# A change to a kernel

A Trainium2 kernel in raw Bass. Each change is traced through the code before it is run; then its result is given, and at the end why.

## The inputs

From the reference program:

~~~python
kernel_name = 'mk_adaln_ffn_d1_seqx_r2_6c5863'
_drawn_inputs = setup_inputs
def setup_inputs(seed: int=0):
    np.random.seed(seed)
    _w = jnp.asarray
    def _rec_inputs():
        import jax
        import jax.numpy as jnp
        _rk = jax.random.key(seed)
        x = -0.000125 + 0.9999 * jax.random.normal(jax.random.fold_in(_rk, 1), (8, 512, 2048), jnp.float32)
        _lenS = 512 - jax.random.randint(jax.random.fold_in(_rk, 7), (8,), 0, max(1, 512 // 4) + 1, jnp.int32)
        _lenS2 = 512 - jax.random.randint(jax.random.fold_in(_rk, 8), (8,), 0, max(1, 512 // 4) + 1, jnp.int32)
        itok_B_3_7 = jax.random.randint(jax.random.fold_in(_rk, 11), (8,), 3, 8, jnp.int32)
        return (x, itok_B_3_7)
    x, itok_B_3_7 = _rec_inputs()
    def _L0_cond_setup():
        import jax, jax.numpy as jnp
        import numpy as np
        RANK = 16
        ALPHA = 16.0
        SCALING = ALPHA / RANK
        N_ADAPTERS = 8
        IN_F = 2048
        OUT_F = 2048
        BATCH = 4
        SEQ = 1024
        key = jax.random.key(seed)
        kx, ka, kb, ki = jax.random.split(key, 4)
        x = jax.random.normal(kx, (BATCH, SEQ, IN_F), dtype=jnp.float32)
        A = jax.random.normal(ka, (N_ADAPTERS, OUT_F, RANK), dtype=jnp.float32) * 0.02
        B = jax.random.normal(kb, (N_ADAPTERS, RANK, IN_F), dtype=jnp.float32) * 0.02
        adapter_ids = jax.random.randint(ki, (BATCH,), 0, N_ADAPTERS, dtype=jnp.int32)
        return {'x': x, 'A': A, 'B': B, 'adapter_ids': adapter_ids}
    _L0_cond_all = _L0_cond_setup()
    _L0_cond_in = {k: v for k, v in _L0_cond_all.items() if k in ('A', 'B')}
    del _L0_cond_all
    def _L0_ffn_setup():
        import jax, jax.numpy as jnp
        import numpy as np
        import math
        B, S, IN, OUT = (4, 1024, 2048, 2048)
        E, R, K = (8, 64, 128)
        SCALE = 64.0 / 64.0
        MULTIPLIER = 1.0
        key = jax.random.key(seed)
        ks = jax.random.split(key, 6)
        return {'x': jax.random.normal(ks[0], (B, S, IN), jnp.float32), 'W_org': jax.random.normal(ks[1], (OUT, IN), jnp.float32) * 0.02, 'lora_down': jax.random.normal(ks[2], (E, IN, R), jnp.float32) * 0.02, 'lora_up': jax.random.normal(ks[3], (E, R, OUT), jnp.float32) * 0.02, 'lora_keys': jax.random.normal(ks[4], (E, K), jnp.float32), 'Wq': jax.random.normal(ks[5], (K, IN), jnp.float32) * 0.02}
    _L0_ffn_all = _L0_ffn_setup()
    _L0_ffn_in = {k: v for k, v in _L0_ffn_all.items() if k in ('W_org', 'lora_down', 'lora_up', 'lora_keys', 'Wq')}
    del _L0_ffn_all
    return {'x': x, 'itok_B_3_7': itok_B_3_7, 'L0_cond_A': _L0_cond_in['A'], 'L0_cond_B': _L0_cond_in['B'], 'L0_ffn_W_org': _L0_ffn_in['W_org'], 'L0_ffn_lora_down': _L0_ffn_in['lora_down'], 'L0_ffn_lora_up': _L0_ffn_in['lora_up'], 'L0_ffn_lora_keys': _L0_ffn_in['lora_keys'], 'L0_ffn_Wq': _L0_ffn_in['Wq']}
def setup_inputs(seed=0):
    import zlib
    import numpy as np
    out = dict(_drawn_inputs(seed))
    spreads = {}
    factors = {'L0_ffn_lora_down': 8.0, 'L0_ffn_lora_up': 8.0, 'L0_ffn_lora_keys': 8.0, 'L0_ffn_Wq': 8.0}
    for name, (base, spread) in spreads.items():
        noise = np.random.default_rng([zlib.crc32(name.encode()), seed]).standard_normal(out[name].shape)
        drawn = base * np.exp(spread * noise) if base else spread * noise
        out[name] = jnp.asarray(drawn.astype(out[name].dtype))
    for name, factor in factors.items():
        out[name] = (out[name] * factor).astype(out[name].dtype)
    return out
~~~

## The kernel

This version passes the check below. Lines that stand in the diff are not repeated here, as marked.

~~~python
import concourse.bass as bass
from concourse import mybir
from contextlib import ExitStack
F32 = mybir.dt.float32
F32R = mybir.dt.float32r
BF16 = mybir.dt.bfloat16
ALU = mybir.AluOpType
ACT = mybir.ActivationFunctionType
AX = mybir.AxisListType
P = 128
PRODUCTS = ((0, 0), (0, 1), (1, 0), (0, 2), (2, 0), (1, 1), (1, 2), (2, 1))
def lora_ffn(nc, x, ids, a_tab, b_tab, w_cat, up, keys_t, ident, sel_x, sel_m, y):
    NB, _, _, S = x.shape
    C = x.shape[2]
    R = a_tab.shape[3]
    O = up.shape[2]
    ER = w_cat.shape[2] - O - P
    KE = ER // P
    E = keys_t.shape[1]
    K = keys_t.shape[0]
    NA = a_tab.shape[0]
    PAIRS = NB // 2
    OJ = O // S
    CW = w_cat.shape[2]
    WCH = 2
    WP = C // WCH
    WRING = 3
    XP = 4
    XC = C // XP
# ... lines 30 to 35 stand in the diff
    ctx = ExitStack()
    with ctx:
        def sb(name, shape, dt):
            return ctx.enter_context(nc.sbuf_tensor(name, shape, dt))
        def pb(name, shape, dt=F32):
            return ctx.enter_context(nc.psum_tensor(name, shape, dt))
        def sem(name):
            return ctx.enter_context(nc.semaphore(name))
        xs = sb("xs", [P, 4 * C * S], F32)
        xv = xs[:, :].rearrange("p (s c t) -> p s c t", s=4, c=C)
        up_sb = sb("up_sb", [P, KE, O], F32)
        pw = sb("pw", [P, PAIRS, S], F32)
# ... lines 48 to 55 stand in the diff
        x_part = [sb(f"x_part{i}", [3 * 32, S], BF16) for i in range(2)]
        x_f = sb("x_f", [64, S], F32)
        x_full, x_rest = x_f[0:R, :], x_f[32:32 + R, :]
        x_slots = [sb(f"x_slots{i}", [P, S], BF16) for i in range(2)]
        m_rest = sb("m_rest", [P, S], F32)
        m_part = [sb(f"m_part{k}", [P, S], BF16) for k in range(3)]
        g_scaled = sb("g_scaled", [P, KE, 2, R], F32)
        selx_sb = sb("selx_sb", [3 * 32, P], BF16)
        selm_sb = sb("selm_sb", [P, 3, 2, P], BF16)
        ident_sb = m_part[0][:, :].bitcast(F32)[:, 0:P]
        wat_sb = m_part[1][:, :].bitcast(F32)[:, 0:NB * R]
        keys_sb = sb("keys_sb", [P, E], F32)
        ka = sb("ka", [R, NB, E], F32)
        ones = sb("ones", [R, P], F32)
        x_sum = [sb(f"x_sum{i}", [R, 1], F32) for i in range(2)]
        sum_wide = [sb(f"sum_wide{i}", [R, P], F32) for i in range(2)]
        smax = sb("smax", [P, 2], F32)
        sdif = sb("sdif", [P, 2, E], F32)
        sexp = sb("sexp", [P, 2, E], F32)
        ssum = sb("ssum", [P, 2], F32)
        srec = sb("srec", [P, 2], F32)
        coef = sdif
        a_raw = xs[:, C * S:C * S + NB * C * R].rearrange("p (b c r) -> p b c r", b=NB, c=C)
        w_ring = xs[:, 2 * C * S:2 * C * S + WRING * WCH * CW].rearrange(
            "p (n c m) -> p n c m", n=WRING, c=WCH)
        bx_ps = [pb(f"bx_ps{i}", [P, S]) for i in range(2)]
        m_ps = pb("m_ps", [P, S])
        sel_ps = [pb(f"sel_ps{i}", [P, S]) for i in range(2)]
        y_ps = [pb(f"y_ps{i}", [P, S]) for i in range(3)]
        NY = len(y_ps)
        p_ps = [y_ps[0], y_ps[1], y_ps[2], sel_ps[0]]
        g_ps, wat_ps = sel_ps[1], m_ps
        const_in = sem("const_in")
        a_in = sem("a_in")
        b_in = [sem(f"b_in{i}") for i in range(2)]
        up_in = sem("up_in")
        w_in = [sem(f"w_in{i}") for i in range(WRING)]
        x_in = [[sem(f"x_in{i}_{k}") for k in range(XP)] for i in range(2)]
        stored = [[sem(f"stored{i}_{k}") for k in range(XP)] for i in range(2)]
        ones_set = sem("ones_set")
        parts_cleared = sem("parts_cleared")
        a_ordered = sem("a_ordered")
        w_used = sem("w_used")
        g_copied = sem("g_copied")
        wat_copied = sem("wat_copied")
        pw_act = sem("pw_act")
        pw_dve = sem("pw_dve")
        gt_mm = sem("gt_mm")
        ka_mm = sem("ka_mm")
        gt_copied = sem("gt_copied")
        ka_copied = sem("ka_copied")
# ... lines 107 to 115 stand in the diff
        wide_done = [sem(f"wide_done{i}") for i in range(2)]
        xr_done = [sem(f"xr_done{i}") for i in range(2)]
        x2_done = [sem(f"x2_done{i}") for i in range(2)]
        x3_done = [sem(f"x3_done{i}") for i in range(2)]
        xsel_mm = [sem(f"xsel_mm{i}") for i in range(2)]
        x_slots_done = [sem(f"x_slots_done{i}") for i in range(2)]
        scores_mm = sem("scores_mm")
        max_done = sem("max_done")
        dif_done = sem("dif_done")
        exp_done = sem("exp_done")
        sum_done = sem("sum_done")
        rec_done = sem("rec_done")
        coef_done = sem("coef_done")
        g_scaled_done = sem("g_scaled_done")
        delta_mm = sem("delta_mm")
        mf_done = sem("mf_done")
        m1_done = sem("m1_done")
        mr_done = sem("mr_done")
        m2_done = sem("m2_done")
        m3_done = sem("m3_done")
        msel_mm = sem("msel_mm")
# ... lines 137 to 142 stand in the diff
        def chunks(pair, i, c, n=1):
            return xs[:, bass.ds((slot_of(pair, i) * C + c) * S, n * S)]
        @block.sync
        def _(sp):
            def load_x(pair, i):
                for k in range(XP):
                    sp.dma_start(chunks(pair, i, k * XC, XC),
                                 x_rows(x, pair, i, k)).then_inc(x_in[i][k], 16)
            def x_rows(t, pair, i, k):
                return t[bass.ds(pair * 2 + i, 1), :, k * XC:(k + 1) * XC, :].rearrange(
                    "b p c t -> (b p) (c t)")
            _, adapter = nc.values_load_multi_w_load_instructions(
                ids[0:1, 0:NB], engines=[mybir.EngineType.SP], min_val=0, max_val=NA - 1)
            for b in range(NB):
                sp.dma_start(a_raw[:, b, :, :].rearrange("p c r -> p (c r)"),
                             a_tab[bass.ds(adapter[b], 1), :, :, :].rearrange("a p c r -> (a p) (c r)")
                             ).then_inc(a_in, 16)
            def load_w(n):
# ... lines 161 to 176 stand in the diff
            for n in range(1, WP):
                if n >= WRING:
                    sp.wait_ge(w_used, n - WRING + 1)
                load_w(n)
            load_x(0, 0)
            sp.wait_ge(a_ordered, XP)
            load_x(0, 1)
# ... lines 184 to 190 stand in the diff
            def store(b, k):
                pair, i = b // 2, b % 2
                sp.wait_ge(y_added, b * C + (k + 1) * XC)
# ... lines 194 to 210 stand in the diff
        @block.tensor
        def _(pe):
            for n in range(WP):
                pe.wait_ge(w_in[n % WRING], 16 * (n // WRING + 1))
                for cc in range(WCH):
                    c = n * WCH + cc
                    if c % XC == 0:
                        pe.wait_ge(a_ordered, c // XC + 1)
                    w = w_ring[:, n % WRING, cc, :]
                    on = dict(start=(c == 0), stop=(c == C - 1))
                    for j in range(OJ):
                        nc.tensor.matmul(p_ps[j][:, :], a_ord[:, c, :], w[:, j * S:(j + 1) * S], **on)
# ... lines 223 to 250 stand in the diff
                mm = nc.tensor.transpose(g_ps[:, k * P:(k + 1) * P], m_rest[:, k * P:(k + 1) * P],
                                         ident_sb)
            mm.then_inc(gt_mm, 1)
            pe.wait_ge(wat_copied, 1)
            for b in range(NB):
# ... lines 256 to 262 stand in the diff
            pe.wait_ge(ka_copied, 1)
            pe.wait_ge(up_in, 16)
            def select_x(pair, i):
                pe.wait_ge(x3_done[i], pair + 1)
                nc.tensor.matmul(sel_ps[i][:, :], selx_sb[:, :], x_part[i][:, :],
                                 start=True, stop=True).then_inc(xsel_mm[i], 1)
            def scores(pair):
                for i in range(2):
                    pe.wait_ge(wide_done[i], pair + 1)
                    mm = nc.tensor.matmul(m_ps[:, i * E:(i + 1) * E], sum_wide[i][:, :],
# ... lines 273 to 288 stand in the diff
                for i in range(2):
                    for j in range(OJ):
                        n = i * OJ + j
                        if n < 2:
                            pe.wait_ge(x_slots_done[n], pair + 1)
                        else:
                            pe.wait_ge(m_slots_done, pair * 2 * OJ + n - 1)
                        for k in range(3):
                            rows = slice(2 * R * j, 2 * R * (j + 1))
                            mm = nc.tensor.matmul(sel_ps[n % 2][:, :], selm_sb[rows, k, i, :],
                                                  m_part[k][rows, :], start=(k == 0), stop=(k == 2))
                        mm.then_inc(msel_mm, 1)
            def update(pair, n):
                i, c = n // C, n % C
                if c % 4 == 0:
                    pe.wait_ge(m_slots_done, pair * 2 * OJ + i * OJ + c // 4 + 1)
                if n >= NY:
# ... lines 306 to 356 stand in the diff
                    act.wait_ge(x3_done[1], pair + 0)
                nc.scalar.copy(x_full, bx_ps[i][0:R, :]).then_inc(xc_done[i], 1)
                act.wait_ge(xf_done[i], pair + 1)
                nc.scalar.activation(x_part[i][0:R, :], x_full, ACT.Copy,
# ... lines 361 to 366 stand in the diff
                act.wait_ge(xsel_mm[i], pair + 1)
                nc.scalar.copy(x_slots[i][:, :], sel_ps[i][:, :]).then_inc(x_slots_done[i], 1)
            def exponentials(pair):
                act.wait_ge(dif_done, pair + 1)
                nc.scalar.activation(sexp[:, :, :], sdif[:, :, :], ACT.Exp,
                                     scale=SCORE_SCALE).then_inc(exp_done, 1)
            def m_to_slots(pair):
                for n in range(2 * OJ):
# ... lines 375 to 423 stand in the diff
        @block.vector
        def _(dve):
            nc.vector.memset(ones[:, :], 1.0).then_inc(ones_set, 1)
            dve.wait_ge(a_in, 16 * NB)
            for k in range(XP):
                cs = slice(k * XC, (k + 1) * XC)
                nc.vector.tensor_copy(a_ord[:, cs, :].rearrange("p c (b r) -> p c b r", b=NB),
                                      a_raw[:, :, cs, :].rearrange("p b c r -> p c b r")).then_inc(a_ordered, 1)
            def b_halves(pair, i):
                dve.wait_ge(b_in[i], pair * 16 + 16)
                raw = b_raw[i][:, :].rearrange("p (q c r) -> p q c r", c=2, r=R)
                high, low = b_split[i][:, :, 0, :, :], b_split[i][:, :, 1, :, :]
                nc.vector.tensor_copy(high, raw).then_inc(b_high_done[i], 1)
# ... lines 437 to 468 stand in the diff
                nc.vector.reciprocal(srec[:, :], ssum[:, :]).then_inc(rec_done, 1)
                dve.wait_ge(rec_done, pair + 1)
                nc.vector.tensor_tensor(coef[:, :, :], sexp[:, :, :], srec[:, :].unsqueeze(2).broadcast_to([P, 2, E]),
                                        ALU.mult).then_inc(coef_done, 1)
                dve.wait_ge(coef_done, pair + 1)
                ce = coef[:, :, :].rearrange("p i (k h) -> p k i h", h=2)
                for h in range(2):
                    rows = slice(h * P // 2, (h + 1) * P // 2)
                    g_in = gt[rows, :, bass.ds(pair * (2 * R), 2 * R)].rearrange("p k (i r) -> p k i r", i=2)
# ... lines 478 to 495 stand in the diff
            def add_update(pair, n):
# ... lines 497 to 561 stand in the diff
    import concourse.bacc as bacc
    from concourse.bass_utils import run_bass_kernel_spmd
    x = np.asarray(inputs["x"])
    ids = np.asarray(inputs["itok_B_3_7"])
    A = np.asarray(inputs["L0_cond_A"])
    B = np.asarray(inputs["L0_cond_B"])
    W = np.asarray(inputs["L0_ffn_W_org"])
    down = np.asarray(inputs["L0_ffn_lora_down"])
    up = np.asarray(inputs["L0_ffn_lora_up"])
    keys = np.asarray(inputs["L0_ffn_lora_keys"])
    Wq = np.asarray(inputs["L0_ffn_Wq"])
    NB, S, D = x.shape
    NA, R = A.shape[0], A.shape[2]
    C = D // P
    E, _, RE = down.shape
    K = Wq.shape[0]
    def by_chunk(t):
        return t.reshape(C, P, -1).transpose(1, 0, 2)
    sel_x = np.zeros((3 * 32, P), ml_dtypes.bfloat16)
    sel_m = np.zeros((P, 3, 2, P), ml_dtypes.bfloat16)
    for s, (mp, xp) in enumerate(PRODUCTS):
        for r in range(R):
            sel_x[xp * 32 + r, s * R + r] = 1
            for i in range(2):
                sel_m[i * R + r::2 * R, mp, i, s * R + r] = 1
    arrays = {
        "x": x.reshape(NB, S, C, P).transpose(0, 3, 2, 1),
        "ids": ids.reshape(1, NB),
        "a_tab": A.reshape(NA, C, P, R).transpose(0, 2, 1, 3),
        "b_tab": B.reshape(NA, R, C, P).transpose(0, 3, 2, 1),
        "w_cat": np.concatenate([by_chunk(W.T), by_chunk(down.transpose(1, 0, 2).reshape(D, E * RE)),
                                 by_chunk(Wq.T)], axis=2),
        "up": up.reshape(E * RE // P, P, D).transpose(1, 0, 2),
        "keys_t": keys.T,
        "ident": np.eye(P, dtype=np.float32),
# ... lines 597 to 603 stand in the diff
        args[name] = nc.dram_tensor(f"in_{name}", arrays[name].shape,
                                    mybir.dt.from_np(arrays[name].dtype), kind="ExternalInput").ap()
    out = nc.dram_tensor("out_y", (NB, P, C, S), F32, kind="ExternalOutput").ap()
    lora_ffn(nc, *args.values(), out)
    r = run_bass_kernel_spmd(nc, [{f"in_{n}": a for n, a in arrays.items()}], core_ids=[0])
    y = r.results[0]["out_y"]
    return y.transpose(0, 3, 2, 1).reshape(NB, S, D)
~~~

## The check

Each version is built for the chip and then run in the instruction-level simulator with its race detector on. The run must end, and the outputs must be finite and agree with the reference within bounds. A version can fail by a data race, a semaphore race, a deadlock, NaN or inf, wrong values, a read of memory that it has not written, or a refusal by the build. The simulator fills memory that was never written with NaN and refuses most reads of bytes that still belong to an earlier tile.

## Change 1, to the kernel above

~~~diff
--- before.py
+++ after.py
@@ -30,6 +30,8 @@
     LAST = PAIRS - 1
     SPLIT = [c for c in range(C) if c % XC != 1]
     NS = len(SPLIT)
+    DEPTH = 4
+    assert NS % DEPTH == 0 and SPLIT[0] == 0 and SPLIT[-1] == C - 1
     SCORE_SCALE = 1.0 / (S * float(K) ** 0.5)
     NPROD = len(PRODUCTS)
     assert NPROD * R == P and 2 * R * OJ == P and E // 2 == KE
@@ -48,8 +50,8 @@
         gt = sb("gt", [P, KE, NB * R], F32)
         b_raw = [sb(f"b_raw{i}", [P, C * R], F32) for i in range(2)]
         b_split = [sb(f"b_split{i}", [P, C // 2, 2, 2, R], F32R) for i in range(2)]
-        x_high = [sb(f"x_high{n}", [P, S], F32R) for n in range(2)]
-        x_low = [sb(f"x_low{n}", [P, S], F32R) for n in range(2)]
+        x_high = [sb(f"x_high{n}", [P, S], F32R) for n in range(DEPTH)]
+        x_low = [sb(f"x_low{n}", [P, S], F32R) for n in range(DEPTH)]
         scratch = sb("scratch", [P, C * P], F32)
         a_ord = scratch[:, :].rearrange("p (c m) -> p c m", c=C)
         m_slots = [scratch[:, i * C * P // 2:(i + 1) * C * P // 2].bitcast(BF16) for i in range(2)]
@@ -107,9 +109,9 @@
         b_high_done = [sem(f"b_high_done{i}") for i in range(2)]
         b_ready = [sem(f"b_ready{i}") for i in range(2)]
         high_done = sem("high_done")
+        low_early = sem("low_early")
         low_done = sem("low_done")
         halves_used = sem("halves_used")
-        bx_done = [sem(f"bx_done{i}") for i in range(2)]
         xc_done = [sem(f"xc_done{i}") for i in range(2)]
         xf_done = [sem(f"xf_done{i}") for i in range(2)]
         x1_done = [sem(f"x1_done{i}") for i in range(2)]
@@ -137,6 +139,9 @@
         m_slots_done = sem("m_slots_done")
         y_mm = sem("y_mm")
         y_added = sem("y_added")
+        EARLY = 3
+        def bx_end(pair, i):
+            return (pair * 2 + i + 1) * NS
         block = ctx.enter_context(nc.Block())
         def slot_of(pair, i):
             return (pair % 2) * 2 + i
@@ -161,16 +166,15 @@
                 sp.dma_start(w_ring[:, n % WRING, :, :].rearrange("p c m -> p (c m)"),
                              w_cat[:, n * WCH:(n + 1) * WCH, :].rearrange("p c m -> p (c m)")
                              ).then_inc(w_in[n % WRING], 16)
-            def load_b(pair, i):
-                if pair > 0:
-                    sp.wait_ge(bx_done[i], pair)
-                b = pair * 2 + i
-                sp.dma_start(b_raw[i][:, :],
+            def load_b(b):
+                if b >= 2:
+                    sp.wait_ge(halves_used, bx_end(b // 2 - 1, b % 2))
+                sp.dma_start(b_raw[b % 2][:, :],
                              b_tab[bass.ds(adapter[b], 1), :, :, :].rearrange("a p c r -> (a p) (c r)")
-                             ).then_inc(b_in[i], 16)
+                             ).then_inc(b_in[b % 2], 16)
             load_w(0)
-            load_b(0, 0)
-            load_b(0, 1)
+            load_b(0)
+            load_b(1)
             for dst, src in ((ident_sb, ident), (keys_sb[:, :], keys_t),
                              (selx_sb[:, :], sel_x), (selm_sb[:, :, :, :], sel_m)):
                 sp.dma_start(dst, src).then_inc(const_in, 16)
@@ -184,7 +188,7 @@
             sp.dma_start(up_sb[:, :, :], up).then_inc(up_in, 16)
             sp.wait_ge(w_used, WP)
             for i in range(2):
-                load_b(1, i)
+                load_b(2 + i)
                 for k in range(XP):
                     sp.wait_ge(x_in[i][k], 16)
                 load_x(1, i)
@@ -194,17 +198,20 @@
                 sp.dma_start(x_rows(y, pair, i, k), chunks(pair, i, k * XC, XC)).then_inc(stored[i][k], 16)
             def reload(b, k):
                 pair, i = b // 2, b % 2
-                if k == 0:
-                    load_b(pair, i)
                 sp.wait_ge(stored[i][k], (pair - 1) * 16)
                 sp.wait_ge(x_in[i][k], pair * 16)
                 sp.dma_start(chunks(pair, i, k * XC, XC),
                              x_rows(x, pair, i, k)).then_inc(x_in[i][k], 16)
             for b in range(NB):
+                ahead = 4 <= b + 3 < NB
+                if ahead:
+                    reload(b + 3, 0)
                 for k in range(XP):
-                    if 4 <= b + 3 < NB:
-                        reload(b + 3, k)
+                    if ahead and k + 1 < XP:
+                        reload(b + 3, k + 1)
                     store(b, k)
+                    if k == 1 and b + 4 < NB:
+                        load_b(b + 4)
             for i in range(2):
                 for k in range(XP):
                     sp.wait_ge(stored[i][k], 16 * PAIRS)
@@ -223,28 +230,30 @@
                     nc.tensor.matmul(g_ps[:, :], a_ord[:, c, :], w[:, O:O + ER], **on)
                     last = nc.tensor.matmul(wat_ps[:, 0:NB * R], w[:, O + ER:CW], a_ord[:, c, :], **on)
                 last.then_inc(w_used, 1)
-            def bx(pair, i, first, end):
-                if first == 0:
+            def bx_chunk(pair, i, c):
+                if c == 0:
                     pe.wait_ge(b_ready[i], pair + 1)
-                for c in range(first * XC, end * XC):
-                    if c in SPLIT:
-                        n = SPLIT.index(c)
-                        pe.wait_ge(low_done, (pair * 2 + i) * NS + n + 1)
-                        b2 = b_split[i][:, :, :, :, :].rearrange("p q h c r -> p (q h c r)")
-                        at = (c // 2 * 4 + c % 2) * R
-                        for half in (x_high, x_low):
-                            mm = nc.tensor.matmul(bx_ps[i][0:48, :], b2[:, at:at + 48], half[n % 2][:, :],
-                                                  start=(c == 0 and half is x_high),
-                                                  stop=(c == C - 1 and half is x_low))
-                        if c < C - 1:
-                            mm.then_inc(halves_used, 1)
+                if c in SPLIT:
+                    n = SPLIT.index(c)
+                    if isinstance(pair, int) and pair * 2 + i < EARLY:
+                        pe.wait_ge(low_early, (pair * 2 + i) * NS + n + 1)
                     else:
-                        pe.wait_ge(x_in[i][c // XC], pair * 16 + 16)
-                        mm = nc.tensor.matmul(bx_ps[i][0:R, :], b_raw[i][:, c * R:(c + 1) * R],
-                                              chunks(pair, i, c), start=False, stop=False)
-                if end == XP:
-                    mm.then_inc(bx_done[i], 1)
-            bx(0, 0, 0, XP)
+                        pe.wait_ge(low_done, (pair * 2 + i - EARLY) * NS + n + 1)
+                    b2 = b_split[i][:, :, :, :, :].rearrange("p q h c r -> p (q h c r)")
+                    at = (c // 2 * 4 + c % 2) * R
+                    for half in (x_high, x_low):
+                        mm = nc.tensor.matmul(bx_ps[i][0:48, :], b2[:, at:at + 48], half[n % DEPTH][:, :],
+                                              start=(c == 0 and half is x_high),
+                                              stop=(c == C - 1 and half is x_low))
+                    mm.then_inc(halves_used, 1)
+                else:
+                    pe.wait_ge(x_in[i][c // XC], pair * 16 + 16)
+                    nc.tensor.matmul(bx_ps[i][0:R, :], b_raw[i][:, c * R:(c + 1) * R],
+                                     chunks(pair, i, c), start=False, stop=False)
+            def bx(pair, i):
+                for c in range(C):
+                    bx_chunk(pair, i, c)
+            bx(0, 0)
             pe.wait_ge(const_in, 16 * 4)
             pe.wait_ge(g_copied, 1)
             for k in range(KE):
@@ -256,7 +265,7 @@
                 mm = nc.tensor.matmul(wat_ps[0:R, b * E:(b + 1) * E], wat_sb[:, b * R:(b + 1) * R],
                                       keys_sb[:, :], start=True, stop=True)
             mm.then_inc(ka_mm, 1)
-            bx(0, 1, 0, XP)
+            bx(0, 1)
             pe.wait_ge(pw_act, 2 * PAIRS)
             pe.wait_ge(pw_dve, 2 * PAIRS)
             pe.wait_ge(gt_copied, 1)
@@ -273,16 +282,15 @@
                                           ka[:, bass.ds(pair * 2 + i, 1), :].rearrange("r b e -> r (b e)"),
                                           start=True, stop=True)
                 mm.then_inc(scores_mm, 1)
-            def delta(pair, first, end):
-                if first == 0:
+            def delta_step(pair, n):
+                k, j = n // OJ, n % OJ
+                if n == 0:
                     pe.wait_ge(g_scaled_done, pair * 2 + 2)
-                for k in range(first, end):
-                    for j in range(OJ):
-                        mm = nc.tensor.matmul(m_ps[2 * R * j:2 * R * (j + 1), :],
-                                              g_scaled[:, k, :, :].rearrange("p i r -> p (i r)"),
-                                              up_sb[:, k, j * S:(j + 1) * S],
-                                              start=(k == 0), stop=(k == KE - 1))
-                if end == KE:
+                mm = nc.tensor.matmul(m_ps[2 * R * j:2 * R * (j + 1), :],
+                                      g_scaled[:, k, :, :].rearrange("p i r -> p (i r)"),
+                                      up_sb[:, k, j * S:(j + 1) * S],
+                                      start=(k == 0), stop=(k == KE - 1))
+                if n == KE * OJ - 1:
                     mm.then_inc(delta_mm, 1)
             def select_m(pair):
                 pe.wait_ge(m3_done, pair + 1)
@@ -306,51 +314,58 @@
                     pe.wait_ge(y_added, pair * 2 * C + n - NY + 1)
                 nc.tensor.matmul(y_ps[n % NY][:, :], m_slots[i][:, c * P:(c + 1) * P],
                                  x_slots[i][:, :], start=True, stop=True).then_inc(y_mm, 1)
-            def batch_updates(pair, i, between):
-                for k in range(C // 4):
-                    for n in range(4):
-                        update(pair, i * C + k * 4 + n)
-                    between(k)
-            def next_bx(pair):
-                return lambda k: bx(pair, 1, k - 1, k) if k else None
             def step(pair, more):
-                batch_updates(pair, 0, next_bx(pair + 1))
-                bx(pair + 1, 1, XP - 1, XP)
+                for n in range(C):
+                    update(pair, n)
+                    bx_chunk(pair + 1, 1, n)
+                for n in range(C, C + 4):
+                    update(pair, n)
                 select_x(pair + 1, 0)
                 scores(pair + 1)
-                batch_updates(pair, 1, lambda k: delta(pair + 1, k - 1, k) if k else None)
-                delta(pair + 1, KE - 1, KE)
+                for n in range(4):
+                    update(pair, C + 4 + n)
+                    if more:
+                        bx_chunk(pair + 2, 0, n)
+                for n in range(8):
+                    delta_step(pair + 1, 2 * n)
+                    update(pair, C + 8 + n)
+                    delta_step(pair + 1, 2 * n + 1)
+                    if more:
+                        bx_chunk(pair + 2, 0, 4 + n)
                 select_x(pair + 1, 1)
                 if more:
-                    bx(pair + 2, 0, 0, XP)
+                    for c in range(12, C):
+                        bx_chunk(pair + 2, 0, c)
                 select_m(pair + 1)
             scores(0)
-            bx(1, 0, 0, XP)
-            select_x(0, 0)
-            delta(0, 0, KE)
-            select_x(0, 1)
+            for c in range(8):
+                bx_chunk(1, 0, c)
+            for n in range(KE * OJ):
+                delta_step(0, n)
+            for i in range(2):
+                select_x(0, i)
+            for c in range(8, C):
+                bx_chunk(1, 0, c)
             select_m(0)
             with pe.Fori(0, PAIRS - 2) as g:
                 step(g, True)
             step(PAIRS - 2, False)
-            for i in range(2):
-                batch_updates(LAST, i, lambda k: None)
+            for n in range(2 * C):
+                update(LAST, n)
         @block.scalar
         def _(act):
             def high_half(pair, i, n):
                 c = SPLIT[n]
                 if n == 0 or c // XC != SPLIT[n - 1] // XC:
                     act.wait_ge(x_in[i][c // XC], pair * 16 + 16)
-                before = (pair * 2 + i) * (NS - 1)
-                if n >= 2:
-                    act.wait_ge(halves_used, before + n - 1)
-                elif i == 1:
-                    act.wait_ge(bx_done[0], pair + 1) if n == 1 else act.wait_ge(halves_used, before)
-                elif not (isinstance(pair, int) and pair == 0):
-                    act.wait_ge(bx_done[1], pair + 0) if n == 1 else act.wait_ge(halves_used, before)
-                nc.scalar.copy(x_high[n % 2][:, :], chunks(pair, i, c)).then_inc(high_done, 1)
-            def x_parts(pair, i):
-                act.wait_ge(bx_done[i], pair + 1)
+                if n >= DEPTH or not (isinstance(pair, int) and pair == 0 and i == 0):
+                    act.wait_ge(halves_used, (pair * 2 + i) * NS + n - DEPTH + 1)
+                nc.scalar.copy(x_high[n % DEPTH][:, :], chunks(pair, i, c)).then_inc(high_done, 1)
+            def high_halves(pair, i, first, end):
+                for n in range(first, end):
+                    high_half(pair, i, n)
+            def x_part_sum(pair, i):
+                act.wait_ge(halves_used, bx_end(pair, i))
                 if i == 1:
                     act.wait_ge(x3_done[0], pair + 1)
                 elif not (isinstance(pair, int) and pair == 0):
@@ -361,6 +376,7 @@
                                      accum_out=x_sum[i][:, :]).then_inc(x1_done[i], 1)
                 act.wait_ge(x1_done[i], pair + 1)
                 nc.scalar.mul(sum_wide[i][:, :], ones[:, :], x_sum[i][:, :]).then_inc(wide_done[i], 1)
+            def x_part_second(pair, i):
                 act.wait_ge(xr_done[i], pair + 1)
                 nc.scalar.copy(x_part[i][32:32 + R, :], x_rest).then_inc(x2_done[i], 1)
             def x_to_slots(pair, i):
@@ -375,49 +391,60 @@
                     act.wait_ge(msel_mm, pair * 2 * OJ + n + 1)
                     nc.scalar.copy(m_slots[n // OJ][:, (n % OJ) * S:(n % OJ + 1) * S],
                                    sel_ps[n % 2][:, :]).then_inc(m_slots_done, 1)
-            def all_high(pair, i):
-                for n in range(NS):
-                    high_half(pair, i, n)
-            def m_parts(pair, beside):
-                beside(0)
-                beside(1)
+            def m_part_first(pair):
                 act.wait_ge(mf_done, pair + 1)
                 nc.scalar.copy(m_part[0][:, :], m_rest[:, :]).then_inc(m1_done, 1)
-                beside(2)
+            def m_part_second(pair):
                 act.wait_ge(mr_done, pair + 1)
                 nc.scalar.copy(m_part[1][:, :], m_rest[:, :]).then_inc(m2_done, 1)
-                for n in range(3, NS):
-                    beside(n)
-            def step(pair, more):
-                all_high(pair + 1, 1)
-                x_parts(pair + 1, 1)
-                x_to_slots(pair + 1, 0)
-                exponentials(pair + 1)
-                x_to_slots(pair + 1, 1)
-                m_parts(pair + 1, (lambda n: high_half(pair + 2, 0, n)) if more else (lambda n: None))
-                if more:
-                    x_parts(pair + 2, 0)
-                m_to_slots(pair + 1)
-            all_high(0, 0)
+            high_halves(0, 0, 0, NS)
             act.wait_ge(ones_set, 1)
             act.wait_ge(parts_cleared, 2)
-            x_parts(0, 0)
+            x_part_sum(0, 0)
+            high_halves(0, 1, 0, 2)
+            x_part_second(0, 0)
             for j in range(OJ // 2):
                 for g in range(PAIRS):
                     nc.scalar.copy(pw[2 * R * j:2 * R * (j + 1), g, :],
                                    p_ps[j][2 * R * g:2 * R * (g + 1), :]).then_inc(pw_act, 1)
-            all_high(0, 1)
-            x_parts(0, 1)
-            for n in range(4):
-                high_half(1, 0, n)
+                    if j == 0:
+                        high_half(0, 1, 2 + g)
+            high_halves(0, 1, 6, NS)
+            high_halves(1, 0, 0, 2)
+            x_part_sum(0, 1)
+            x_part_second(0, 1)
+            high_halves(1, 0, 2, 4)
             exponentials(0)
-            for n in range(4, NS):
-                high_half(1, 0, n)
-            x_to_slots(0, 0)
-            x_parts(1, 0)
-            m_parts(0, lambda n: None)
-            x_to_slots(0, 1)
+            high_halves(1, 0, 4, 10)
+            for i in range(2):
+                x_to_slots(0, i)
+            m_part_first(0)
+            high_half(1, 0, 10)
+            m_part_second(0)
+            high_half(1, 0, 11)
             m_to_slots(0)
+            def step(pair, more):
+                high_halves(pair + 1, 1, 0, 2)
+                x_part_sum(pair + 1, 0)
+                high_half(pair + 1, 1, 2)
+                x_part_second(pair + 1, 0)
+                high_halves(pair + 1, 1, 3, NS)
+                x_part_sum(pair + 1, 1)
+                x_part_second(pair + 1, 1)
+                x_to_slots(pair + 1, 0)
+                if more:
+                    high_halves(pair + 2, 0, 0, 3)
+                exponentials(pair + 1)
+                if more:
+                    high_halves(pair + 2, 0, 3, 9)
+                x_to_slots(pair + 1, 1)
+                if more:
+                    high_halves(pair + 2, 0, 9, 11)
+                m_part_first(pair + 1)
+                if more:
+                    high_half(pair + 2, 0, 11)
+                m_part_second(pair + 1)
+                m_to_slots(pair + 1)
             with act.Fori(0, PAIRS - 2) as g:
                 step(g, True)
             step(PAIRS - 2, False)
@@ -437,32 +464,30 @@
                 dve.wait_ge(b_high_done[i], pair + 1)
                 nc.vector.tensor_tensor(low, raw, high.bitcast(F32), ALU.subtract).then_inc(b_ready[i], 1)
             def low_half(pair, i, n):
-                count = (pair * 2 + i) * NS + n + 1
-                dve.wait_ge(high_done, count)
-                nc.vector.tensor_tensor(x_low[n % 2][:, :], chunks(pair, i, SPLIT[n]),
-                                        x_high[n % 2][:, :].bitcast(F32), ALU.subtract).then_inc(low_done, 1)
-            def low_piece(pair, i, k):
-                for n in range(NS):
-                    if SPLIT[n] // XC == k:
-                        low_half(pair, i, n)
-            def all_low(pair, i):
-                for n in range(NS):
+                dve.wait_ge(high_done, (pair * 2 + i) * NS + n + 1)
+                nc.vector.tensor_tensor(x_low[n % DEPTH][:, :], chunks(pair, i, SPLIT[n]),
+                                        x_high[n % DEPTH][:, :].bitcast(F32), ALU.subtract).then_inc(low_early, 1)
+            def low_halves(pair, i, first, end):
+                for n in range(first, end):
                     low_half(pair, i, n)
-            def x_rests(pair, i):
+            def x_whole(pair, i):
                 dve.wait_ge(xc_done[i], pair + 1)
                 nc.vector.tensor_tensor(x_full, bx_ps[i][32:32 + R, :], x_full, ALU.add).then_inc(xf_done[i], 1)
+            def x_left(pair, i):
                 dve.wait_ge(x1_done[i], pair + 1)
                 nc.vector.tensor_tensor(x_rest, x_full, x_part[i][0:R, :], ALU.subtract).then_inc(xr_done[i], 1)
+            def x_part_third(pair, i):
                 dve.wait_ge(x2_done[i], pair + 1)
                 nc.vector.tensor_tensor(x_part[i][64:64 + R, :], x_rest, x_part[i][32:32 + R, :],
                                         ALU.subtract).then_inc(x3_done[i], 1)
-            def coefficients(pair):
+            def score_differences(pair):
                 dve.wait_ge(scores_mm, pair + 1)
                 s = m_ps[:, 0:2 * E].rearrange("p (i e) -> p i e", i=2)
                 nc.vector.reduce_max(smax[:, :], s, AX.X).then_inc(max_done, 1)
                 dve.wait_ge(max_done, pair + 1)
                 nc.vector.tensor_tensor(sdif[:, :, :], s, smax[:, :].unsqueeze(2).broadcast_to([P, 2, E]),
                                         ALU.subtract).then_inc(dif_done, 1)
+            def coefficients(pair):
                 dve.wait_ge(exp_done, pair + 1)
                 nc.vector.reduce_sum(ssum[:, :], sexp[:, :, :], AX.X).then_inc(sum_done, 1)
                 dve.wait_ge(sum_done, pair + 1)
@@ -478,18 +503,16 @@
                     nc.vector.tensor_tensor(g_scaled[rows, :, :, :], g_in,
                                             ce[rows, :, :, h].unsqueeze(3).broadcast_to([P // 2, KE, 2, R]),
                                             ALU.mult).then_inc(g_scaled_done, 1)
-            def m_rests(pair, beside):
-                beside(0)
-                beside(1)
+            def m_sum(pair):
                 dve.wait_ge(delta_mm, pair + 1)
                 nc.vector.tensor_tensor(m_rest[:, :], m_ps[:, :],
                                         pw[:, bass.ds(pair, 1), :].rearrange("p g t -> p (g t)"),
                                         ALU.add).then_inc(mf_done, 1)
-                beside(2)
+            def m_left(pair):
                 dve.wait_ge(m1_done, pair + 1)
                 nc.vector.tensor_tensor(m_rest[:, :], m_rest[:, :], m_part[0][:, :],
                                         ALU.subtract).then_inc(mr_done, 1)
-                beside(3)
+            def m_part_third(pair):
                 dve.wait_ge(m2_done, pair + 1)
                 nc.vector.tensor_tensor(m_part[2][:, :], m_rest[:, :], m_part[1][:, :],
                                         ALU.subtract).then_inc(m3_done, 1)
@@ -497,65 +520,94 @@
                 dve.wait_ge(y_mm, pair * 2 * C + n + 1)
                 xc = chunks(pair, n // C, n % C)
                 nc.vector.tensor_tensor(xc, y_ps[n % NY][:, :], xc, ALU.add).then_inc(y_added, 1)
-            def add_updates(pair, i, between):
-                for k in range(C // 4):
-                    for n in range(4):
-                        add_update(pair, i * C + k * 4 + n)
-                    between(k)
+            def add_updates(pair, first, end):
+                for n in range(first, end):
+                    add_update(pair, n)
             b_halves(0, 0)
             b_halves(0, 1)
             dve.wait_ge(w_used, WP)
             nc.vector.tensor_copy(m_rest[:, :], g_ps[:, :]).then_inc(g_copied, 1)
             nc.vector.tensor_copy(wat_sb, wat_ps[:, 0:NB * R]).then_inc(wat_copied, 1)
-            all_low(0, 0)
+            low_halves(0, 0, 0, NS)
             dve.wait_ge(parts_cleared, 2)
-            x_rests(0, 0)
-            for j in range(OJ // 2, OJ):
-                for g in range(PAIRS):
-                    nc.vector.tensor_copy(pw[2 * R * j:2 * R * (j + 1), g, :],
-                                          p_ps[j][2 * R * g:2 * R * (g + 1), :]).then_inc(pw_dve, 1)
+            x_whole(0, 0)
             dve.wait_ge(gt_mm, 1)
             nc.vector.tensor_copy(gt[:, :, :].rearrange("p k m -> p (k m)"), g_ps[:, :]).then_inc(gt_copied, 1)
             dve.wait_ge(ka_mm, 1)
             nc.vector.tensor_copy(ka[:, :, :].rearrange("r b e -> r (b e)"),
                                   wat_ps[0:R, 0:NB * E]).then_inc(ka_copied, 1)
-            all_low(0, 1)
-            x_rests(0, 1)
+            low_halves(0, 1, 0, 2)
+            x_left(0, 0)
+            for j in range(OJ // 2, OJ):
+                for g in range(PAIRS):
+                    nc.vector.tensor_copy(pw[2 * R * j:2 * R * (j + 1), g, :],
+                                          p_ps[j][2 * R * g:2 * R * (g + 1), :]).then_inc(pw_dve, 1)
+                    if j == OJ // 2:
+                        low_half(0, 1, 2 + g)
+            x_part_third(0, 0)
+            low_halves(0, 1, 6, NS)
             b_halves(1, 0)
-            for n in range(4):
-                low_half(1, 0, n)
+            low_halves(1, 0, 0, 2)
+            x_whole(0, 1)
+            x_left(0, 1)
+            x_part_third(0, 1)
+            low_halves(1, 0, 2, 4)
             dve.wait_ge(gt_copied, 1)
+            score_differences(0)
+            coefficients(0)
+            low_halves(1, 0, 4, 10)
+            b_halves(1, 1)
             dve.wait_ge(pw_act, 2 * PAIRS)
             dve.wait_ge(pw_dve, 2 * PAIRS)
-            coefficients(0)
-            for n in range(4, NS):
-                low_half(1, 0, n)
-            x_rests(1, 0)
-            b_halves(1, 1)
-            m_rests(0, lambda n: None)
+            m_sum(0)
+            low_half(1, 0, 10)
+            m_left(0)
+            low_half(1, 0, 11)
+            m_part_third(0)
             def step(pair, more):
-                add_updates(pair, 0, lambda k: low_piece(pair + 1, 1, k - 1) if k else None)
-                low_piece(pair + 1, 1, XP - 1)
-                x_rests(pair + 1, 1)
+                add_updates(pair, 0, 6)
+                x_whole(pair + 1, 0)
+                add_updates(pair, 6, 8)
+                x_left(pair + 1, 0)
+                add_updates(pair, 8, 10)
+                x_part_third(pair + 1, 0)
                 if more:
                     b_halves(pair + 2, 0)
+                add_updates(pair, 10, C)
+                x_whole(pair + 1, 1)
+                add_update(pair, C)
+                x_left(pair + 1, 1)
+                add_update(pair, C + 1)
+                x_part_third(pair + 1, 1)
+                add_updates(pair, C + 2, C + 4)
+                score_differences(pair + 1)
+                add_update(pair, C + 4)
                 coefficients(pair + 1)
-                add_updates(pair, 1, lambda k: None)
-                m_rests(pair + 1, (lambda n: low_half(pair + 2, 0, n)) if more else (lambda n: None))
+                add_updates(pair, C + 5, C + 12)
                 if more:
-                    for n in range(4, NS):
-                        low_half(pair + 2, 0, n)
-                    x_rests(pair + 2, 0)
                     b_halves(pair + 2, 1)
+                add_updates(pair, C + 12, 2 * C)
+                m_sum(pair + 1)
+                m_left(pair + 1)
+                m_part_third(pair + 1)
             with dve.Fori(0, PAIRS - 2) as g:
                 step(g, True)
             step(PAIRS - 2, False)
-            for i in range(2):
-                add_updates(LAST, i, lambda k: None)
+            add_updates(LAST, 0, 2 * C)
         @block.gpsimd
         def _(pool):
             for i in range(2):
                 nc.gpsimd.memset(x_part[i][:, :], 0.0).then_inc(parts_cleared, 1)
+            def low_halves(pair, i):
+                for n in range(NS):
+                    pool.wait_ge(high_done, (pair * 2 + i) * NS + n + 1)
+                    nc.gpsimd.tensor_tensor(x_low[n % DEPTH][:, :], chunks(pair, i, SPLIT[n]),
+                                            x_high[n % DEPTH][:, :].bitcast(F32),
+                                            ALU.subtract).then_inc(low_done, 1)
+            with pool.Fori(1, PAIRS - 1) as g:
+                low_halves(g, 1)
+                low_halves(g + 1, 0)
+            low_halves(LAST, 1)
 def kernel(**inputs):
     import numpy as np
     import ml_dtypes
@@ -597,7 +649,7 @@
         "sel_x": sel_x,
         "sel_m": sel_m,
     }
-    nc = bacc.Bacc("TRN2", target_bir_lowering=False, num_devices=1)
+    nc = bacc.Bacc("TRN2", target_bir_lowering=False, num_devices=1, dynamic_dma_scratch_size=1024)
     args = {}
     for name in arrays:
         arrays[name] = np.ascontiguousarray(arrays[name])
~~~

### Trace

1. The hunks in order.
 - Constants: `DEPTH = 4` and an assert.
 - `x_high`, `x_low`: two slots become four.
 - Semaphores: `low_early` is new, `bx_done` goes; `EARLY`, `bx_end` are new.
 - SP: `load_b(b)` waits on `halves_used`; the reload and load order changes.
 - PE: `bx_chunk`, `delta_step`, and a finer interleave in `step` and the prologue.
 - ACT: `x_parts` becomes `x_part_sum` and `x_part_second`; new prologue and `step` order.
 - DVE: `x_rests`, `coefficients` and `m_rests` are cut up; new order; low halves of the first three batches only.
 - Pool: the low halves of the remaining batches.
 - Host: `dynamic_dma_scratch_size=1024`.

2. Sizes: C=16, XC=4, PAIRS=4, OJ=KE=4, R=16. `SPLIT` holds c with c%4 != 1: 0,2,3,4,6,7,8,10,11,12,14,15, so NS=12. 12%4=0, the first is 0 and the last is 15; the assert holds. Item n=2 is c=3 and n=3 is c=4.

3. Does the space fit? In KiB: `xs` 128, `up_sb` 32, `pw` 8, `gt` 2, `b_raw` 2, `b_split` 4, `x_high` 8, `x_low` 8, `scratch` 8, `x_part` 2, `x_f` 2, `x_slots` 2, `m_rest` 2, `m_part` 3: 211. The small ones (`g_scaled` 512 B, `selx_sb` 256, `selm_sb` 1536, `ka` 256, `ones` 512, `sum_wide` 1024, and about 200 B more) add about 4.2. The total is near 215.2. The Trainium skill's SBUF page gives 224 KiB active less the descriptor scratch; with that scratch cut to 1 KiB, 223 remain. Every DMA in the printed lines is issued from SP, which needs no software descriptor ring. It fits.

4. Slot reuse of `x_high` and `x_low`. `high_half` waits `halves_used >= (pair*2+i)*NS + n - DEPTH + 1`. For batch 1, n=0 that is 9, which is item 8 of batch 0, the previous user of slot 0. `halves_used` now fires on every split chunk, on the `x_low` matmul, the later of the two. DVE or Pool writes `x_low` only after `high_done`, hence after that release. Ordered.

5. Do the two low semaphores count alike on both sides? DVE writes batches (0,0), (0,1), (1,0): for (0,1) n is 0-1, 2-5, 6-11; for (1,0) it is 0-1, 2-3, 4-9, 10, 11. That is 36 on `low_early`. Pool writes (1,1), (2,0), (2,1), (3,0), then (3,1) on `low_done`, and PE subtracts EARLY=3. In the loop `pair` is not an int, so `low_done` is taken, and its first index is (0+1)*2+1=3. The counts match. Pool's operands are all in SBUF, so the ban on PSUM is not touched.

6. Is `bx_ps` protected without `bx_done`? `bx_chunk(pair+2, 0, 0)` waits `b_ready[0] >= pair+3`. DVE raises that in `b_halves(pair+2, 0)`, after `x_whole(pair+1, 0)`, the last reader of `bx_ps[0]`. For i=1, `b_halves(pair+2, 1)` follows `x_whole(pair+1, 1)`. Reloading `b_raw` waits `bx_end` of the batch that used it. Closed.

7. Prologue, run by hand.
 - PE's `bx_chunk(1,0,0..7)` uses items 0-5. ACT's `high_halves(1, 0, 4, 10)` needs `halves_used` 25 to 30, and 30 is exactly item 5.
 - DVE reaches `low_halves(1, 0, 4, 10)` after `coefficients(0)`, whose `exp_done` ACT raises before those high halves.
 - PE's `delta_step`, `select_x(0, i)` and `bx_chunk(1,0,8..)` follow. High 10 needs 31 (c=8) and comes after `m_part_first(0)`, which needs `m_sum(0)` and so `delta_mm`, already issued.
 - High 11 follows `m_part_second(0)`, which needs `m_left(0)`; DVE runs that after low 10.
 The prologue ends, with `high_done` = 36 and `low_early` = 36.

8. Steady state, pair = 0. The four programs begin thus.
 - PE: `for n in range(C): update(pair, n)` then `bx_chunk(pair + 1, 1, n)`.
 - ACT: `high_halves(pair + 1, 1, 0, 2)`, then `x_part_sum(pair + 1, 0)`, and only afterwards `high_half(pair + 1, 1, 2)`.
 - DVE: `add_updates(pair, 0, 6)`, then `x_whole(pair + 1, 0)`.
 - Pool: `low_halves(1, 1)`, each waiting `high_done`.
 Can ACT get through `x_part_sum(1, 0)` before PE needs the third high half?

9. ACT. High items 0 and 1 of batch 3 wait `halves_used` 33 and 34; batch (1,0) has reached 36. `high_done` becomes 38. `x_part_sum(1, 0)` passes `halves_used >= 36` and `x3_done[1] >= 1`, copies `bx_ps[0]` (`xc_done[0]` = 2), then meets `act.wait_ge(xf_done[i], pair + 1)`, so `xf_done[0] >= 2`. The only writer of `xf_done` is `x_whole`. DVE's prologue called it for (0,0) and (0,1) only, so `xf_done[0]` is 1 and the next increment is `x_whole(1, 0)` in this step.

10. DVE. Before that call come `add_update(0, 0)` to `add_update(0, 5)`, each waiting `dve.wait_ge(y_mm, pair * 2 * C + n + 1)`. The last needs `y_mm >= 6`, and n=4 needs 5.

11. PE. Update 0, chunk 0 (item 0, `low_done >= 1`); update 1, chunk 1 (not split, waits only `x_in[1][0]`); update 2, chunk 2 (item 1, `low_done >= 2`); update 3 (`y_added >= 1`), `y_mm` = 4; chunk 3, item 2, `low_done >= (3-3)*12+2+1 = 3`. Update 4 comes after chunk 3 in PE's stream. The Trainium skill's TensorE page says matmuls start and complete in program order, only weight loads being pulled ahead, so update 4 cannot pass.

12. Pool. `low_done` = 3 needs `high_done >= 3*12+2+1 = 39`; it stands at 38. The 39th comes from `high_half(1, 1, 2)`, behind ACT's wait in step 9.

13. The circle: PE at chunk 3 waits for Pool, Pool for ACT's third high half, ACT at `xf_done[0] >= 2` for DVE's `x_whole(1, 0)`, and DVE at `add_update(0, 4)` for `y_mm >= 5`, which PE raises only past chunk 3. Could the deeper ring break it? Four slots permit high 2, since `halves_used` 35 is met, but ACT's program order holds it back. Could another increment of `xf_done[0]` or `low_done` arrive? Each has a single writer, both inside the circle.

14. The remaining place, SP: its stores wait on `y_added`, which stops at 4, so SP waits too and frees nobody.

15. Weighing. The space, the slot ring, the split counters and the PSUM reuse close. The circle of step 13 depends on no timing and is met in the first loop trip, before any output is complete. The forecast is that all engines stop there and the run does not end.

Verdict before the run: it deadlocks (chance of passing: 4 in 100).

### Result

The version deadlocked.

~~~text
DeadlockException: Deadlock detected!
simulate(): machine quiescent with 12 timeline(s) still parked — deadlock:
  Core 0: PL waits for ACT, ACT waits for DVE, DVE waits for PE, PE waits for PL.
  The program has branches, so an instruction said to be still to come may never run.
  Core 0: PL is stuck at I-3201 (FusedRegOps, just before kernel.py:604): high_done (Sem140) is 38 and must be >= 39. ACT I-1551 (TensorCopy, kernel.py:363) adds 1 on each pass of its loop, and ACT is stuck in that loop at I-1584; 35 more instructions would add to it.
  Core 0: ACT is stuck at I-1584 (Activation, kernel.py:375): xf_done0 (Sem146) is 1 and must be >= 2. DVE I-2217 (TensorTensor, kernel.py:475) would add 1, but comes 6 instructions after I-3166, where DVE is stuck; 1 more instruction would add to it.
  Core 0: DVE is stuck at I-3166 (FusedRegOps, just before kernel.py:522): y_mm (Sem178) is 4 and must be >= 5. PE I-680 (Matmult, kernel.py:315) adds 1 on each pass of its loop, and PE i
~~~

## Trying a fix

Step 13 found this circle: `high_done` 38 of 39, `xf_done0` 1 of 2, `y_mm` 4 of 5; the text is cut at PE. ACT must issue items 0 to 3 before `x_part_sum(pair + 1, 0)`, and item 4 before `x_part_second`, since `x_left` follows `add_update(pair, 7)`.

~~~diff
--- before.py
+++ after.py
@@ -425,9 +425,9 @@
             m_to_slots(0)
             def step(pair, more):
-                high_halves(pair + 1, 1, 0, 2)
+                high_halves(pair + 1, 1, 0, 4)
                 x_part_sum(pair + 1, 0)
-                high_half(pair + 1, 1, 2)
+                high_half(pair + 1, 1, 4)
                 x_part_second(pair + 1, 0)
-                high_halves(pair + 1, 1, 3, NS)
+                high_halves(pair + 1, 1, 5, NS)
                 x_part_sum(pair + 1, 1)
                 x_part_second(pair + 1, 1)
~~~

In step 0, items 0 to 3 wait for `halves_used` 33 to 36, already reached, so PE gets past chunk 4 to update 5 and `x_whole` runs. Item 4 needs 37, from chunk 0; update 7 and `x_left` follow. Twelve items remain per batch, and space is unchanged. The later loads, adds and second half of `step` close when traced. The risk is a race that the deadlock hid, or one resting on left-out lines. Chance of passing: 86 in 100.

The patched version passed the check.

The run confirms that the patched order ends with right values and no reported race in the simulator; it was not run on a chip. It cures the fault: ACT's list changes, and no count or wait is loosened. It gives up some of the change's overlap, since `x_part_sum(pair + 1, 0)` now follows four conversions and `x_part_second` also follows item 4, behind chunk 0. No run shows that moving item 4 was needed.

## Why change 1 failed

The rule comes from the code: each engine runs its list in order, so a list must not hold a product behind a wait which that product has to release through other engines. Before the change, `x_parts(pair + 2, 0)` and `x_rests(pair + 2, 0)` stood in the same step as the products `bx(pair + 2, 0, 0, XP)`, behind that step's conversions and updates, and `all_high(pair + 1, 1)` waited for no such sum. The change moves these sums into the next step, where ACT meets the wait for `x_whole(pair + 1, 0)` before it issues the conversions that PE needs to get to update 5.

A chip would hang too: every instruction that would still raise one of the four awaited semaphores comes later in one of the four stuck lists, and the Trainium skill's page on debugging hangs names unsatisfiable waits as a cause.

The trace in hindsight. The forecast was right, by the real cause. Step 13 decided it, closing the circle from steps 9 to 12.

Step 14 can be made exact: `store(0, 0)` needs `y_added >= 4` and passes, and SP stops at `store(0, 1)`, which needs 8; the conclusion stands.

The first result settles that the build accepted the space of step 3 and that the prologue of step 7 ran through. The patched version shows that the four-slot ring, the split counters and the PSUM reuse of steps 4 to 6 raise no complaint in the check.

To carry over. When work is interleaved more finely across engines, or part of a stage moves to another engine, walk every engine's list to the first trip's waits and check that no producer sits behind a wait which that product must release, including through a third engine.
